# A change to a kernel

A Trainium2 kernel in raw Bass. Each change is traced through the code before it is run; then its result is given, and at the end why.

## The inputs

From the reference program:

~~~python
kernel_name = 'mk_gnn_resnorm_d4_gnn_r16_01fff4'
~~~

The reference program's inputs, by name, type and shape:

~~~text
x: float32 [6250, 128]
src: int32 [100000]
dst: int32 [100000]
edge_attr_3: float32 [100000, 3]
edge_weight: float32 [100000]
L0_gnn_W_att_w: float32 [128, 128]
L0_gnn_W_att_b: float32 [128]
L0_gnn_W1_w: float32 [128, 128]
L0_gnn_W1_b: float32 [128]
L0_gnn_W2_w: float32 [128, 128]
L0_gnn_W2_b: float32 [128]
L0_gnn_a: float32 [256, 1]
L1_gnn_Wq: float32 [128, 128]
L1_gnn_Wk: float32 [128, 128]
L1_gnn_Wv: float32 [128, 128]
L1_gnn_We: float32 [3, 4]
L1_gnn_Wo: float32 [128, 128]
L1_gnn_bo: float32 [128]
L1_gnn_Wm: float32 [256, 128]
L1_gnn_bm: float32 [128]
L2_gnn_We1: float32 [256, 64]
L2_gnn_be1: float32 [64]
L2_gnn_We2: float32 [64, 64]
L2_gnn_be2: float32 [64]
L2_gnn_Wn1: float32 [192, 128]
L2_gnn_bn1: float32 [128]
L2_gnn_Wn2: float32 [128, 128]
L2_gnn_bn2: float32 [128]
L3_gnn_W1: float32 [128, 128]
L3_gnn_b1: float32 [128]
L3_gnn_W2: float32 [128, 128]
L3_gnn_b2: float32 [128]
~~~

## The kernel

This version passes the check below. Parts that the changes do not touch are left out, as marked.

~~~python
import concourse.bass as bass
from concourse import mybir
from contextlib import ExitStack
F32 = mybir.dt.float32
BF16 = mybir.dt.bfloat16
I32 = mybir.dt.int32
U32 = mybir.dt.uint32
ALU = mybir.AluOpType
ACT = mybir.ActivationFunctionType
AX = mybir.AxisListType
P = 128
D = 128
N, E = 6250, 100000
ET = -(-E // P)
BT = 4
NT = -(-N // (P * BT)) * BT
NB = NT // BT
NP = NT * P
G = 4
RING = 4
USED = -(-N // P)
STEPS = -(-(ET + USED - 1) // (G * RING)) * G * RING
GROUPS = STEPS // G
ITERS = GROUPS // RING
SB = -(-STEPS // P)
COLS = SB * P
CG = 8
CRING = 12
CSLOTS = CG * CRING
# ... lines 30 to 33 left out
AW = 132
H, HD = 4, 32
EH = 64
PAD_DST = 1 << 20
SORT = 8 * P
SORT_TILES = SORT
KEY_TOP = 1 << 30
KEY_BITS = 13
KEY_PAD = 511.75
SCALE = float(HD) ** -0.5
# ... lines 44 to 46 left out
    def __init__(self, eng, sem, base=0):
        self.eng, self.sem, self.base, self.n = eng, sem, base, 0
# ... lines 49 to 51 left out
    def wait(self):
        self.eng.wait_ge(self.sem, self.base + self.n)
# ... lines 54 to 63 left out
def build(nc, x, edge_i, edge_f, W_att_w, W_att_b, W1_w, W1_b, W2_w, W2_b, a_vec,
# ... lines 65 to 67 left out
    with ctx:
        def sb(name, shape, dt=F32):
            return ctx.enter_context(nc.sbuf_tensor(name, shape, dt))
        early, early_sems = ExitStack(), []
        def sem(name, early_only=True):
            if early_only and early_sems is not None:
                early_sems.append(early.enter_context(nc.semaphore(name)))
                return early_sems[-1]
# ... lines 76 to 82 stand in the diff
        t4 = dram("table_gcn2", [NP, D])
        sorted_dram = dram("sorted_dram", [SORT_TILES, P])
        step2_slot_dram = nc.dram_tensor("step2_slot_dram", [COLS], I32, kind="Internal").ap()
        step2_node_dram = nc.dram_tensor("step2_node_dram", [COLS], I32, kind="Internal").ap()
# ... lines 87 to 94 left out
        ring = arena[:, NT * 3 * D // 2:NT * 3 * D // 2 + RING * G * 2 * D].rearrange("p (s d) -> p s d", s=RING * G)
        conv_ring = arena[:, 0:CSLOTS * D]
        ROW2 = 3 * EH // 2
        at = [CSLOTS * ROW2]
        mlp_ring = arena[:, 0:at[0]].bitcast(BF16)
        def arena_rows(words, rows=P):
# ... lines 101 to 106 left out
        dst_score = look[:, 0:NT, :].rearrange("p t c -> p (t c)").bitcast(F32)[:, 0:NP]
        dis = sb("dis", [P, NT])
        neg_max = sb("neg_max", [P, NT + G - 1])
# ... lines 110 to 116 stand in the diff
        ew_now = sb("ew_now", [P, RING * CG])
        bias_now = sb("bias_now", [P, RING, G * H])
        hot = sb("hot", [P, RING, G, P], BF16)
        hotf = sb("hotf", [P, RING, G, P])
        hotT = sb("hotT", [P, RING, G * P], BF16)
        wide = sb("wide", [P, RING, G, AW])
        lg = sb("lg", [P, RING, 2, G * H])
        small = sb("small", [P, RING, 8 * G])
        junk = sb("junk", [P, 2, G * D])
        put_i = sb("put_i", [P, RING, G], I32)
        iota_i = sb("iota_i", [P, P], I32)
        iota = sb("iota", [P, P])
        iota_b = sb("iota_b", [P, P], BF16)
        ident = sb("ident", [P, P])
        ident_b = sb("ident_b", [P, P], BF16)
# ... lines 132 to 137 stand in the diff
        eps = sb("eps", [P, 1])
# ... lines 139 to 164 left out
        ringf = ring[:, :, :].rearrange("p a b -> p (a b)")
        tA, tB, tC, tX, tN, tY = (ringf[:, n * BT * D:(n + 1) * BT * D].rearrange("p (t d) -> p t d", t=BT) for n in range(6))
        tT0 = ringf[:, 6 * BT * D:6 * BT * D + BT * AW].rearrange("p (t c) -> p t c", t=BT)
# ... lines 168 to 174 left out
        last_i = key[0:1, 0:ET].bitcast(I32)
        tabf = tab[:, :, :].rearrange("p t c -> p (t c)")
# ... lines 177 to 191 left out
        rel2 = tabf[:, keep:keep + COLS]
        dst2_t = tabf[:, keep + COLS:keep + 2 * COLS].bitcast(I32)
        pair = [ctx.enter_context(nc.psum_tensor(f"pair{n}", [P, 1024], F32)) for n in range(4)]
# ... lines 195 to 202 stand in the diff
        zeros2 = wide[0:1, :, :, :].rearrange("p a b c -> p (a b c)")[:, P + 2 * CG * EH:2 * P + 3 * CG * EH].bitcast(BF16)[:, 0:512]
        hot8 = hotf[:, :, :, :].rearrange("p a b c -> p (a b c)").rearrange("p (k u e) -> p k u e", k=2, u=CG)
        step_slot = hot[:, :, :, :].rearrange("p a b c -> p (a b c)").bitcast(I32)[0:1, 0:STEPS]
        step_offset = hotT[:, :, :].rearrange("p a b -> p (a b)").bitcast(I32)[0:1, 0:STEPS]
        zeros = wide[0:1, 0, :, :].rearrange("p u c -> p (u c)").bitcast(BF16)[:, 0:512]
        slot_i = sb("slot_i", [P, SB], I32)
        rounds = sem("gather_rounds", False)
        gathered = [sem(f"gathered{g}", False) for g in range(RING)]
        conv_gathered = [sem(f"conv_gathered{g}", False) for g in range(CRING)]
        conv_count = [0] * CRING
        slots_out = sem("slots_out", False)
        gcount = [0]
        v, s_, t_, q_ = nc.vector, nc.scalar, nc.tensor, nc.gpsimd
        loaded_dst, loaded_w, loaded_x = sem("loaded_dst"), sem("loaded_w"), sem("loaded_x")
        iota_made, const_made = sem("iota_made"), sem("const_made")
        prep_v = sem("prep_vector")
        node_out, steps_got, keys_done, tiles_done = sem("node_out"), sem("steps_got"), sem("keys_done"), sem("tiles_done")
# ... lines 220 to 225 stand in the diff
        with nc.Block() as block:
            @block.sync
            def _(sp):
                with nc.allow_non_contiguous_dma(reason="last dst of each tile, columns of biases"):
                    sp.dma_start(last_i[:, :], edge_i[:, 2 * P - 1:2 * P].rearrange("t one -> one t")).then_inc(loaded_dst, 16)
# ... lines 231 to 264 left out
                    sp.wait_ge(rows_cleared, 1)
                    for b in range(SB):
                        n = min(P, ET - b * P)
                        sp.dma_start(tile_rows[0:n, b, :, :].rearrange("p e r -> p (e r)"), edge_i[b * P:b * P + n, :]).then_inc(loaded_tiles, 16)
                    sp.wait_ge(tiles_done, 1)
                    sp.dma_start(step_node_dram.rearrange("(b p) -> p b", p=P), part_i[:, :]).then_inc(node_out, 16)
                    sp.wait_ge(node_out, 16)
                    sp.dma_start(step_node[:, :], step_node_dram.rearrange("(one s) -> one s", one=1)).then_inc(node_in, 16)
                    sp.wait_ge(slots_done, 1)
                    sp.dma_start(step_slot_dram.rearrange("(b p) -> p b", p=P), slot_i[:, :]).then_inc(slots_out, 16)
                sp.wait_ge(loaded_x, 16)
                sp.wait_ge(loaded_w, NW[0])
                sp.wait_ge(node_in, 16)
                sp.wait_ge(slots_out, 16)
            @block.gpsimd
            def _(pool):
                q_.iota(iota_i[:, :], pattern=[[1, P]], base=0, channel_multiplier=0).then_inc(iota_made, 1)
# ... lines 282 to 288 stand in the diff
                for b in range(SB):
                    at = bass.IndirectOffsetOnAxis(ap=put_i[:, :, :].rearrange("p a b -> p (a b)")[:, b:b + 1].bitcast(U32), axis=0)
                    q_.indirect_dma_start(got_i[:, b, :], None, edge_i, at).then_inc(steps_got, 16)
                    q_.indirect_dma_start(got_f[:, b, :], None, edge_f, at).then_inc(steps_got, 16)
# ... lines 293 to 295 left out
            def _(dve):
# ... lines 297 to 336 left out
                v.tensor_copy(slot_i[:, :], slot).then_inc(slots_done, 1)
                dve.wait_ge(loaded_tiles, 16 * SB)
                v.tensor_copy(tile_rows_f.rearrange("p (b r) -> p b r", b=SB), tile_rows[:, :, 0, :]).then_inc(tiles_ready, 1)
# ... lines 340 to 342 left out
                v.tensor_copy(part_i[:, :], small[:, 0, 0:SB]).then_inc(tiles_done, 1)
                ch(v.tensor_scalar(out=small[:, 3, 0:SB], in0=small[:, 2, 0:SB], scalar1=float(P), scalar2=None, op0=ALU.mult))
# ... lines 345 to 350 stand in the diff
                for b in range(SB):
                    last = v.tensor_scalar(out=got_if[:, b, P:2 * P], in0=got_if[:, b, P:2 * P],
                                           scalar1=small[:, 3, b:b + 1], scalar2=None, op0=ALU.subtract)
                last.then_inc(rows_ready, 1)
                for b in range(SB):
                    at = slice(b * P, (b + 1) * P)
# ... lines 357 to 413 left out
        def tiles(b):
            return bass.ds(b * BT, BT)
# ... lines 416 to 419 left out
        def place(k, g, placed, *columns):
            for now, every in columns + ((idx_now, src_i),):
                last = s_.copy(now[:, g * G:(g + 1) * G], every[:, bass.ds(k * G, G)])
            last.then_inc(placed, 1)
# ... lines 424 to 456 left out
        def normalize(ch, b, y, outs, std):
# ... lines 458 to 460 left out
            for u in range(BT):
                last = v.tensor_scalar(out=outs[u], in0=y[:, u, :], scalar1=mv[:, u, 0:1], scalar2=stat[:, u, 6:7],
                                       op0=ALU.subtract, op1=ALU.mult)
            return last
# ... lines 465 to 670 stand in the diff
        assert SHARE * NB <= COLS
        with nc.Block() as block:
            @block.gpsimd
            def _(pool):
                pool.sem_inc(x_T, 1)
                with pool.Fori(0, NB) as b:
                    pool.wait_ge(x_T, b + 1)
                    pool.sem_inc(rounds, 1)
                    q_.tensor_copy(tX[:, :, :], xs[:, tiles(b), :]).then_inc(x_staged, 1)
# ... lines 680 to 694 left out
            def _(act):
                with act.Fori(0, NB) as b:
                    act.wait_ge(x_T, b + 2)
                    s_.copy(rT[:, 0, :], bank[0][:, :]).then_inc(xT_kept, 1)
                    act.wait_ge(score_mm, b + 1)
                    s_.activation(dst_score[:, bass.ds(b * BT * P, BT * P)], bank[3][:, :], ACT.Identity, bias=wad[:, 1:2])
# ... lines 701 to 725 left out
            def _(sp):
# ... lines 727 to 776 stand in the diff
                    nodes = nodes_of(dve, regs, g)
                    dve.wait_ge(l0_placed, k + 1)
# ... lines 779 to 796 left out
                def back(i, g):
                    k = i * RING + g
                    nodes = nodes_of(dve, regs, g)
                    def add(u):
                        here = flat(acc[:, bass.ds(nodes[u], 1), 0:D + 2])
                        if u:
                            dve.wait_ge(l0_acc[u - 1], k + 1)
                        else:
                            dve.wait_ge(l0_sum, k + 1)
                            dve.wait_ge(l0_acc[G - 1], k + 2)
# ... lines 807 to 823 stand in the diff
             "hn", "c", "mixed", "prod", "prodT", "prodT_kept", "mm", "xn", "xnT", "xnT_kept", "kv_mm", "q_mm", "kv_kept", "q0",
# ... lines 825 to 991 left out
            def _(pool):
                with pool.Fori(0, ITERS) as i:
                    for g in range(RING):
                        gather(pool, i * RING + g, g, t1, 2 * D, l1_placed, t1_out)
# ... lines 996 to 1050 left out
                def turn(i, g):
                    pe.wait_ge(l1_hot, i * RING + g + 1)
                    for u in range(G):
                        last = t_.transpose(TR[:, :].bitcast(BF16)[:, u * P:(u + 1) * P], hot[:, g, u, :], ident_b[:, :])
                    last.then_inc(l1_hotT, 1)
# ... lines 1056 to 1164 left out
            def _(sp):
                for used in early_sems[0::4]:
                    sp.sem_clear(used)
            @block.scalar
            def _(act):
                for used in early_sems[1::4]:
                    act.sem_clear(used)
            @block.vector
            def _(dve):
                for used in early_sems[2::4]:
                    dve.sem_clear(used)
            @block.tensor
            def _(pe):
                for used in early_sems[3::4]:
                    pe.sem_clear(used)
# ... lines 1180 to 1421 left out
                def turn(k, g):
                    pe.wait_ge(l2_hot, k + 1)
                    at_least(pe, l2_hot_kept, k, 0)
                    for u in range(CG):
                        last = t_.transpose(TR.bitcast(BF16)[:, u * P:(u + 1) * P], hot_b8[:, g % 2, u, :], ident_b[:, :])
                    last.then_inc(l2_hotT, 1)
# ... lines 1428 to 1676 left out
                    def step(i, g, k):
                        act.wait_ge(summed, k + 1)
                        if not isinstance(k, int) or k + LAG + 1 < CTILE_GROUPS:
                            place_tiles(k + LAG + 1, (g + LAG + 1) % CRING)
                        place_steps(k + RING, g + RING).then_inc(placed, 1)
# ... lines 1682 to 1770 left out
            def _(act):
                with act.Fori(0, NB) as b:
                    act.wait_ge(n4_rT, b + 1)
                    s_.activation(rT[:, 0, :], bank[0][:, :], ACT.Relu, bias=bg1c[:, 0:1]).then_inc(n4_rT_kept, 1)
            @block.gpsimd
            def _(pool):
                pool.wait_ge(n4_own, NB)
                q_.memset(acc_all[:, :, :], 0.0)
            @block.sync
            def _(sp):
                sp.sem_inc(n4_kept, 1)
                with sp.Fori(0, NB) as b:
                    sp.wait_ge(n4_kept, b + 2)
                    sp.dma_start(t4.rearrange("(t p) c -> p t c", p=P)[:, tiles(b), :], tab[:, tiles(b), 0:D]).then_inc(t4_out, 16)
                sp.wait_ge(t4_out, 16 * NB)
# ... lines 1786 to 1811 left out
            def _(act):
                with act.Fori(0, NB) as b:
                    root(act, b, n5_var, n5_std)
# ... lines 1815 to 1827 left out
            def _(sp):
                with sp.Fori(0, NB) as b:
                    sp.wait_ge(n5_done, b + 1)
                    sp.dma_start(out.rearrange("(t p) c -> p t c", p=P)[:, tiles(b), :], tab[:, tiles(b), 0:D]).then_inc(n5_out, 16)
                sp.wait_ge(n5_out, 16 * NB)
# ... lines 1833 to 1857 left out
~~~

## The check

Each version is built for the chip and then run in the instruction-level simulator with its race detector on. The run must end, and the outputs must be finite and agree with the reference within bounds. A version can fail by a data race, a semaphore race, a deadlock, NaN or inf, wrong values, a read of memory that it has not written, or a refusal by the build. The simulator fills memory that was never written with NaN and refuses most reads of bytes that still belong to an earlier tile.

## Change 1, to the kernel above

~~~diff
--- before.py
+++ after.py
@@ -76,7 +76,7 @@
             return ctx.enter_context(nc.semaphore(name))
         def dram(name, shape):
             return nc.dram_tensor(name, shape, F32, kind="Internal").ap()
-        t0 = dram("table_attention", [NP, AW])
+        t0 = dram("table_attention", [NP, 2 * D])
         t1 = dram("table_key_value", [NP, 2 * D])
         t2 = nc.dram_tensor("table_edge_mlp", [NP, 3 * EH], BF16, kind="Internal").ap()
         t3 = dram("table_gcn1", [NP, D])
@@ -110,7 +110,7 @@
         src_i = sb("src_i", [P, COLS], I32)
         rel = sb("rel", [P, COLS])
         ew = sb("ew", [P, COLS])
-        key = sb("key", [P, COLS])
+        key = sb("key", [P, SORT])
         step_node = sb("step_node", [1, COLS], I32)
         idx_now = sb("idx_now", [P, CSLOTS], I32)
         rel_now = sb("rel_now", [P, CSLOTS])
@@ -132,6 +132,8 @@
         part_i = sb("part_i", [P, SB], I32)
         part = sb("part", [P, SB])
         sign = sb("sign", [P, 2])
+        part1 = sb("part1", [P, SB])
+        tiny = sb("tiny", [P, 4, SB])
         sign_i = sb("sign_i", [P, 1], I32)
         pick_last = sb("pick_last", [P, P])
         ones = sb("ones", [P, P])
@@ -195,8 +197,9 @@
         bank = [pair[n // 2][:, (n % 2) * 512:(n % 2 + 1) * 512] for n in range(8)]
         tile_rows = ringf[:, 0:2 * COLS].bitcast(I32).rearrange("p (b e r) -> p b e r", b=SB, e=2)
         tile_rows_f = ringf[:, 2 * COLS:3 * COLS]
-        sort_a = ringf[:, 2 * COLS:2 * COLS + SORT]
-        sort_b = ringf[:, 2 * COLS + SORT:2 * COLS + 2 * SORT]
+        pad_key = tile_rows_f.rearrange("p (b r) -> p b r", b=SB)
+        sort_a = hot[:, :, :, :].rearrange("p a b c -> p (a b c)").bitcast(F32)
+        sort_b = hotT[:, :, :].rearrange("p a b -> p (a b)").bitcast(F32)
         hot_b8 = hot[:, :, :, :].rearrange("p a b c -> p (a b c)").rearrange("p (k u e) -> p k u e", k=2, u=CG)
         hotT8 = hotT[:, :, :].rearrange("p a b -> p (a b)").rearrange("p (k e) -> p k e", k=2)
         s2 = wide[:, :, :, :].rearrange("p a b c -> p (a b c)")[:, P:P + 2 * CG * EH].rearrange("p (k e) -> p k e", k=2)
@@ -220,6 +223,7 @@
         rows_ready, rows_T, rows_kept = sem("rows_ready"), sem("rows_T"), sem("rows_kept")
         w_T, scratch_used, node_in = sem("w_T"), sem("scratch_used"), sem("node_in")
         tile_row_done, keys_T = sem("tile_row_done"), sem("keys_T")
+        sort_v, pick_made = sem("sort_vector"), sem("pick_made")
         rows_cleared, loaded_tiles, slots_done, tiles_ready, tiles_T = (
             sem("rows_cleared"), sem("loaded_tiles"), sem("slots_done"), sem("tiles_ready"), sem("tiles_T"))
         NW = [0]
@@ -282,7 +286,10 @@
                 q_.iota(part_i[:, :], pattern=[[P, SB]], base=0, channel_multiplier=1).then_inc(iota_made, 1)
                 q_.iota(src_i[0:1, 0:ET], pattern=[[1, ET]], base=0, channel_multiplier=0).then_inc(iota_made, 1)
                 q_.memset(ident[:, :], 0.0).then_inc(iota_made, 1)
-                pool.wait_ge(iota_made, 4)
+                q_.memset(pick_last[:, :], 0.0).then_inc(iota_made, 1)
+                pool.wait_ge(iota_made, 5)
+                q_.affine_select(out=pick_last[:, :], in_=pick_last[:, :], compare_op=ALU.not_equal, fill=1.0,
+                                 base=1 - P, pattern=[[0, P]], channel_multiplier=1).then_inc(pick_made, 1)
                 q_.affine_select(out=ident[:, :], in_=ident[:, :], compare_op=ALU.not_equal, fill=1.0,
                                  base=0, pattern=[[-1, P]], channel_multiplier=1).then_inc(const_made, 1)
                 pool.wait_ge(keys_done, 1)
@@ -345,6 +352,25 @@
                 dve.wait_ge(tiles_T, 1)
                 ch(v.tensor_copy(src_t[:, 0:512], bank[6][:, :]))
                 ch(v.tensor_copy(src_t[:, 512:COLS], bank[7][:, 0:COLS - 512]))
+                keys_i = key[:, 0:COLS].bitcast(I32).rearrange("p (b r) -> p b r", b=SB)
+                ch(v.tensor_scalar(out=keys_i, in0=tile_rows[:, :, 0, :], scalar1=KEY_BITS, scalar2=KEY_TOP,
+                                   op0=ALU.logical_shift_left, op1=ALU.bitwise_or))
+                ch(v.tensor_scalar(out=pad_key, in0=tile_rows[:, :, 1, :], scalar1=float(1 << KEY_BITS), scalar2=KEY_PAD, op0=ALU.is_ge, op1=ALU.mult))
+                ch(v.tensor_copy(sign_i[:, :], part[:, 0:1]))
+                ch(v.memset(key[:, COLS:SORT], KEY_PAD))
+                ch(v.tensor_scalar(out=part1[:, :], in0=part[:, :], scalar1=1.0, scalar2=None, op0=ALU.add))
+                ch.wait()
+                ch(v.tensor_tensor(out=keys_i, in0=keys_i, in1=tile_rows[:, :, 1, :], op=ALU.bitwise_or))
+                ch(v.tensor_scalar(out=sign_i[:, :], in0=sign_i[:, :], scalar1=1, scalar2=None, op0=ALU.bitwise_and))
+                ch.wait()
+                ch(v.tensor_tensor(out=key[:, 0:COLS], in0=key[:, 0:COLS], in1=tile_rows_f, op=ALU.max))
+                ch(v.tensor_copy(sign[:, 1:2], sign_i[:, :]))
+                ch.wait()
+                odd = key[:, :].rearrange("p (m h) -> p m h", h=2)[:, :, 1]
+                ch(v.tensor_scalar(out=odd, in0=odd, scalar1=-1.0, scalar2=None, op0=ALU.mult))
+                ch(v.tensor_scalar(out=sign[:, 0:1], in0=sign[:, 1:2], scalar1=-2.0, scalar2=1.0, op0=ALU.mult, op1=ALU.add))
+                ch.wait()
+                ch(v.tensor_scalar(out=sign[:, 1:2], in0=sign[:, 0:1], scalar1=-1.0, scalar2=None, op0=ALU.mult))
                 dve.wait_ge(steps_got, 32 * SB)
                 ch(v.tensor_copy(got_if, got_i))
                 ch.wait()
@@ -465,206 +491,6 @@
         def root(act, b, var, std):
             act.wait_ge(var, b + 1)
             s_.activation(stat[:, :, 6], mv[:, :, 1], ACT.Sqrt, bias=eps[:, 0:1]).then_inc(std, 1)
-        (sort_v, sort_rows, sort_T, sort_kept, sort_written, sort_last, sort_lastB, sort_steps, sort_got, sort_rel, sort_relT, sort_slots, sort_nodes,
-         sort_out, sort_iota, sort_pick) = (sem(f"sort_{n}") for n in (
-             "vector", "rows", "T", "kept", "written", "last", "last_spread", "steps", "got", "rel", "rel_T", "slots", "nodes", "out", "iota", "pick"))
-        TURNS = 15
-        with nc.Block() as block:
-            tile_iota_i = tabf[:, 0:SORT].bitcast(I32)
-            tile_iota = tabf[:, SORT:2 * SORT]
-            last_tile_i = tabf[:, 2 * SORT:3 * SORT].bitcast(I32)
-            last_tile = ringf[:, 0:SORT]
-            picked = ringf[:, SORT:SORT + COLS].bitcast(I32)
-            turned = []
-            @block.vector
-            def _(dve):
-                ch = Chain(dve, sort_v)
-                now, then = sort_a, sort_b
-                def ordered(a, b, lo, hi, swapped=None):
-                    for out, op in ((lo, ALU.min), (hi, ALU.max)):
-                        if swapped is None:
-                            ch(v.tensor_tensor(out=out, in0=a, in1=b, op=op))
-                        else:
-                            neg, plain = (b, a) if swapped else (a, b)
-                            ch(v.scalar_tensor_tensor(out=out, in0=neg, scalar=-1.0, in1=plain, op0=ALU.mult, op1=op))
-                def merge(source, out, d):
-                    x, y = (t.rearrange("p (m h d) -> p m h d", h=2, d=d) for t in (source, out))
-                    ordered(x[:, :, 0, :], x[:, :, 1, :], y[:, :, 0, :], y[:, :, 1, :])
-                def first_merge(source, out, k, limit):
-                    if 2 * k <= limit:
-                        x, y = (t.rearrange("p (m s h d) -> p m s h d", s=2, h=2, d=k // 2) for t in (source, out))
-                        for s in range(2):
-                            ordered(x[:, :, s, 0, :], x[:, :, s, 1, :], y[:, :, s, 0, :], y[:, :, s, 1, :], swapped=(s == 0))
-                    else:
-                        x, y = (t.rearrange("p (m h d) -> p m h d", h=2, d=k // 2) for t in (source, out))
-                        ordered(x[:, :, 0, :], x[:, :, 1, :], y[:, :, 0, :], y[:, :, 1, :], swapped=True)
-                keys_i = now[:, 0:COLS].bitcast(I32).rearrange("p (b r) -> p b r", b=SB)
-                pads = then[:, 0:COLS].rearrange("p (b r) -> p b r", b=SB)
-                ch(v.tensor_scalar(out=keys_i, in0=tile_rows[:, :, 0, :], scalar1=KEY_BITS, scalar2=KEY_TOP,
-                                   op0=ALU.logical_shift_left, op1=ALU.bitwise_or))
-                ch(v.tensor_scalar(out=pads, in0=tile_rows[:, :, 1, :], scalar1=float(1 << KEY_BITS), scalar2=KEY_PAD, op0=ALU.is_ge, op1=ALU.mult))
-                ch(v.tensor_copy(sign_i[:, :], part[:, 0:1]))
-                ch(v.memset(now[:, COLS:SORT], KEY_PAD))
-                ch.wait()
-                ch(v.tensor_tensor(out=keys_i, in0=keys_i, in1=tile_rows[:, :, 1, :], op=ALU.bitwise_or))
-                ch(v.tensor_scalar(out=sign_i[:, :], in0=sign_i[:, :], scalar1=1, scalar2=None, op0=ALU.bitwise_and))
-                ch.wait()
-                ch(v.tensor_tensor(out=now[:, 0:COLS], in0=now[:, 0:COLS], in1=then[:, 0:COLS], op=ALU.max))
-                ch(v.tensor_copy(sign[:, 1:2], sign_i[:, :]))
-                ch.wait()
-                odd = now.rearrange("p (m h) -> p m h", h=2)[:, :, 1]
-                ch(v.tensor_scalar(out=odd, in0=odd, scalar1=-1.0, scalar2=None, op0=ALU.mult))
-                ch(v.tensor_scalar(out=sign[:, 0:1], in0=sign[:, 1:2], scalar1=-2.0, scalar2=1.0, op0=ALU.mult, op1=ALU.add))
-                ch.wait()
-                ch(v.tensor_scalar(out=sign[:, 1:2], in0=sign[:, 0:1], scalar1=-1.0, scalar2=None, op0=ALU.mult))
-                k = 2
-                while k < SORT:
-                    ch.wait()
-                    first_merge(now, then, k, SORT)
-                    now, then = then, now
-                    d = k // 4
-                    while d:
-                        ch.wait()
-                        merge(now, then, d)
-                        now, then = then, now
-                        d //= 2
-                    k *= 2
-                half = SORT // 2
-                ch.wait()
-                ch(v.tensor_scalar(out=ringf[:, 0:half], in0=now[:, half:SORT], scalar1=sign[:, 1:2], scalar2=None, op0=ALU.mult))
-                ch.wait()
-                for out, op in ((then[:, 0:half], ALU.min), (then[:, half:SORT], ALU.max)):
-                    ch(v.scalar_tensor_tensor(out=out, in0=now[:, 0:half], scalar=sign[:, 0:1], in1=ringf[:, 0:half], op0=ALU.mult, op1=op))
-                now, then = then, now
-                d = half // 2
-                def merges(d):
-                    nonlocal now, then
-                    while d:
-                        ch.wait()
-                        merge(now, then, d)
-                        now, then = then, now
-                        d //= 2
-                def turn():
-                    nonlocal now, then
-                    ch.wait()
-                    turned.append((now, then))
-                    dve.sem_inc(sort_rows, 1)
-                    now, then = then, now
-                    dve.wait_ge(sort_kept, 2 * len(turned))
-                merges(d)
-                k = 2
-                while k <= P:
-                    turn()
-                    first_merge(now, then, k, P)
-                    now, then = then, now
-                    merges(k // 4)
-                    turn()
-                    merge(now, then, half)
-                    now, then = then, now
-                    merges(half // 2)
-                    k *= 2
-                turn()
-                assert len(turned) == TURNS
-                source = now
-                ch(v.tensor_scalar(out=dst2_t.rearrange("q (p b) -> q b p", b=SORT // P),
-                                   in0=source.bitcast(I32).rearrange("q (b p) -> q b p", p=P)[:, :, 0:COLS * P // SORT],
-                                   scalar1=(1 << KEY_BITS) - 1, scalar2=None, op0=ALU.bitwise_and))
-                ch(v.tensor_scalar(out=last_tile_i, in0=source.bitcast(I32), scalar1=KEY_BITS + 7, scalar2=63,
-                                   op0=ALU.logical_shift_right, op1=ALU.bitwise_and))
-                ch.wait()
-                v.tensor_copy(last_tile, last_tile_i).then_inc(sort_last, 1)
-                dve.wait_ge(sort_iota, 1)
-                ch(v.tensor_copy(tile_iota, tile_iota_i))
-                ch.wait()
-                dve.wait_ge(sort_lastB, 1)
-                keys2 = last_tile_i.bitcast(F32)
-                dve.wait_ge(sort_last, 1)
-                ch(v.tensor_add(keys2, tile_iota, pair[1][:, :]))
-                ch.wait()
-                ch(v.memset(tile_iota, 1.0))
-                ch.wait()
-                for b in range(SB):
-                    ch.wait()
-                    ch(v.scalar_tensor_tensor(out=tabf[:, 0:SORT], in0=keys2, scalar=part[:, b:b + 1], in1=tile_iota,
-                                              op0=ALU.is_lt, op1=ALU.mult, accum_out=small[:, 0, b:b + 1]))
-                ch.wait()
-                e, node = small[:, 1, 0:SB], small[:, 2, 0:SB]
-                ch(v.tensor_scalar(out=e, in0=small[:, 0, 0:SB], scalar1=float(ET - 1), scalar2=None, op0=ALU.min))
-                ch.wait()
-                v.tensor_copy(put_i[:, :, :].rearrange("p a b -> p (a b)")[:, 0:SB], e).then_inc(sort_steps, 1)
-                ch(v.tensor_sub(node, part[:, :], e))
-                ch.wait()
-                ch(v.tensor_scalar(out=small[:, 3, 0:SB], in0=node, scalar1=float(P), scalar2=None, op0=ALU.mult))
-                ch(v.tensor_scalar(out=node, in0=node, scalar1=float(NT - 1), scalar2=None, op0=ALU.min))
-                ch.wait()
-                v.tensor_copy(part_i[:, :], node).then_inc(sort_nodes, 1)
-                for m in (8 * CSLOTS, 4 * CSLOTS, 2 * CSLOTS, CSLOTS):
-                    ch(v.tensor_scalar(out=small[:, 3, SB:2 * SB], in0=e, scalar1=float(m), scalar2=float(-m), op0=ALU.is_ge, op1=ALU.mult))
-                    ch.wait()
-                    ch(v.tensor_add(e, e, small[:, 3, SB:2 * SB]))
-                    ch.wait()
-                v.tensor_copy(slot_i[:, :], e).then_inc(sort_slots, 1)
-                dve.wait_ge(sort_got, 16 * SB)
-                ch(v.tensor_scalar(out=picked, in0=picked, scalar1=KEY_BITS, scalar2=(1 << KEY_BITS) - 1,
-                                   op0=ALU.logical_shift_right, op1=ALU.bitwise_and))
-                ch.wait()
-                src2 = tabf[:, 0:COLS]
-                ch(v.tensor_copy(src2, picked))
-                ch.wait()
-                for b in range(SB):
-                    at = slice(b * P, (b + 1) * P)
-                    last = v.tensor_scalar(out=src2[:, at], in0=src2[:, at], scalar1=small[:, 3, b:b + 1], scalar2=None, op0=ALU.subtract)
-                last.then_inc(sort_rel, 1)
-                dve.wait_ge(sort_relT, 1)
-                v.tensor_copy(rel2[:, 0:512], bank[0])
-                ch(v.tensor_copy(rel2[:, 512:COLS], bank[1][:, 0:COLS - 512]))
-                ch.wait()
-            @block.tensor
-            def _(pe):
-                for n, (rows, _) in enumerate(turned):
-                    pe.wait_ge(sort_rows, n + 1)
-                    for b in range(SORT // P):
-                        last = t_.transpose(pair[0][:, b * P:(b + 1) * P], rows[:, b * P:(b + 1) * P], ident[:, :])
-                        if b % 4 == 3:
-                            last.then_inc(sort_T, 1)
-                pe.wait_ge(sort_pick, 1)
-                pe.wait_ge(sort_last, 1)
-                for h in range(2):
-                    last = t_.matmul(bank[2 + h][:, :], pick_last[:, :], last_tile[:, h * 512:(h + 1) * 512], start=True, stop=True)
-                last.then_inc(sort_lastB, 1)
-                pe.wait_ge(sort_rel, 1)
-                for b in range(SB):
-                    last = t_.transpose(bank[b // 4][:, b % 4 * P:(b % 4 + 1) * P], tabf[:, b * P:(b + 1) * P], ident[:, :])
-                last.then_inc(sort_relT, 1)
-            @block.scalar
-            def _(act):
-                for n, (_, columns) in enumerate(turned):
-                    for h in range(2):
-                        act.wait_ge(sort_T, 2 * n + h + 1)
-                        s_.copy(columns[:, h * 512:(h + 1) * 512], bank[h]).then_inc(sort_kept, 1)
-            @block.gpsimd
-            def _(pool):
-                q_.iota(tile_iota_i, pattern=[[1, SORT // P], [SORT // P, P]], base=0, channel_multiplier=0).then_inc(sort_iota, 1)
-                q_.memset(pick_last[:, :], 0.0).then_inc(sort_out, 1)
-                pool.wait_ge(sort_out, 1)
-                q_.affine_select(out=pick_last[:, :], in_=pick_last[:, :], compare_op=ALU.not_equal, fill=1.0,
-                                 base=1 - P, pattern=[[0, P]], channel_multiplier=1).then_inc(sort_pick, 1)
-                pool.wait_ge(sort_steps, 1)
-                pool.wait_ge(sort_written, 16)
-                for b in range(SB):
-                    at = bass.IndirectOffsetOnAxis(ap=put_i[:, :, :].rearrange("p a b -> p (a b)")[:, b:b + 1].bitcast(U32), axis=0)
-                    q_.indirect_dma_start(picked.bitcast(F32)[:, b * P:(b + 1) * P], None, sorted_dram, at).then_inc(sort_got, 16)
-            @block.sync
-            def _(sp):
-                final = turned[-1][0]
-                sp.wait_ge(sort_rows, TURNS)
-                sp.dma_start(sorted_dram.rearrange("(p t) e -> p (t e)", p=P), final).then_inc(sort_written, 16)
-                with nc.allow_non_contiguous_dma(reason="step tables"):
-                    sp.wait_ge(sort_nodes, 1)
-                    sp.dma_start(step2_node_dram.rearrange("(b p) -> p b", p=P), part_i[:, :]).then_inc(sort_out, 16)
-                    sp.wait_ge(sort_slots, 1)
-                    sp.dma_start(step2_slot_dram.rearrange("(b p) -> p b", p=P), slot_i[:, :]).then_inc(sort_out, 16)
-                sp.wait_ge(sort_out, 33)
         x_staged, x_T, xT_kept, t0_mm, t0_kept, score_mm, t0_out, t0_free, n0_v = (
             sem(f"n0_{n}") for n in ("x_staged", "x_T", "xT_kept", "t0_mm", "t0_kept", "score_mm", "t0_out", "t0_free", "vector"))
         SHARE = -(-STEPS // NB)
@@ -727,50 +553,182 @@
                 sp.sem_inc(t0_free, 1)
                 with sp.Fori(0, NB) as b:
                     sp.wait_ge(t0_kept, b + 2)
-                    sp.dma_start(t0.rearrange("(t p) c -> p t c", p=P)[:, tiles(b), :], tT0[:, :, :]).then_inc(t0_out, 16)
+                    sp.dma_start(t0.rearrange("(t p) c -> p t c", p=P)[:, tiles(b), 0:AW], tT0[:, :, :]).then_inc(t0_out, 16)
                     sp.wait_ge(t0_out, 16 * b + 16)
                     sp.sem_inc(t0_free, 1)
         l0_placed, l0_logit, l0_wide, l0_sum, l0_v, l0_p = (
             sem(f"l0_{n}") for n in ("placed", "logit", "wide", "sum", "vector", "prob"))
         l0_acc = [sem(f"l0_acc{u}") for u in range(G)]
+        (sort_rows, sort_T, sort_kept, sort_written, sort_last, sort_lastB, sort_steps, sort_got, sort_rel, sort_relT, sort_slots, sort_nodes,
+         sort_out) = (sem(f"sort_{n}") for n in (
+             "rows", "T", "kept", "written", "last", "last_spread", "steps", "got", "rel", "rel_T", "slots", "nodes", "out"))
+        turned, late = [], {}
+        def unrolled(step):
+            for k in range(GROUPS):
+                step(k // RING, k % RING, min(k, RING), min(GROUPS - 1 - k, RING))
         with nc.Block() as block:
-            @block.gpsimd
-            def _(pool):
-                with pool.Fori(0, ITERS) as i:
-                    for g in range(RING):
-                        gather(pool, i * RING + g, g, t0, AW, l0_placed, t0_out)
-            @block.scalar
-            def _(act):
-                for k in range(RING):
-                    place(k, k, l0_placed, (rel_now, rel), (ew_now, ew))
-                with act.Fori(0, ITERS) as i:
-                    for g in range(RING):
-                        k = i * RING + g
-                        act.wait_ge(l0_logit, k + 1)
-                        s_.activation(small[:, g, 0:G], lg[:, g, 1, 0:G], ACT.Exp).then_inc(l0_p, 1)
-                        s_.copy(wide[:, g, :, D + 1], ew_now[:, g * G:(g + 1) * G])
-                        act.wait_ge(l0_p, k + 1)
-                        for u in range(G):
-                            last = s_.activation(wide[:, g, u, 0:D + 1], ring[:, g * G + u, 0:D + 1], ACT.Identity,
-                                                 scale=small[:, g, u:u + 1])
-                        last.then_inc(l0_wide, 1)
-                        act.wait_ge(l0_wide, k + 1)
-                        place(k + RING, g, l0_placed, (rel_now, rel), (ew_now, ew))
-            @block.tensor
-            def _(pe):
-                with pe.Fori(0, ITERS) as i:
-                    for g in range(RING):
-                        k = i * RING + g
-                        pe.wait_ge(l0_wide, k + 1)
-                        pe.wait_ge(l0_acc[G - 1], k + 1)
-                        for u in range(G):
-                            last = t_.matmul(bank[2 * (g % 2) + u // 2][:, (u % 2) * AW:(u % 2) * AW + D + 2],
-                                             hotf[:, g, u, :], wide[:, g, u, 0:D + 2], start=True, stop=True)
-                        last.then_inc(l0_sum, 1)
             @block.vector
             def _(dve):
                 regs = node_regs(dve, "l0_node", RING)
-                def step(i, g, past):
+                now_at = [0]
+                def sorting():
+                    ch = Chain(dve, sort_v)
+                    now, then, other = key[:, :], sort_a, sort_b
+                    def ordered(a, b, lo, hi, negated=None):
+                        for out, op in ((lo, ALU.min), (hi, ALU.max)):
+                            if negated is None:
+                                ch(v.tensor_tensor(out=out, in0=a, in1=b, op=op))
+                            else:
+                                neg, plain = (b, a) if negated else (a, b)
+                                ch(v.scalar_tensor_tensor(out=out, in0=neg, scalar=-1.0, in1=plain, op0=ALU.mult, op1=op))
+                    def merge(source, out, d):
+                        x, y = (t.rearrange("p (m h d) -> p m h d", h=2, d=d) for t in (source, out))
+                        ordered(x[:, :, 0, :], x[:, :, 1, :], y[:, :, 0, :], y[:, :, 1, :])
+                    def first_merge(source, out, k, limit):
+                        if 2 * k <= limit:
+                            x, y = (t.rearrange("p (m s h d) -> p m s h d", s=2, h=2, d=k // 2) for t in (source, out))
+                            for s in range(2):
+                                ordered(x[:, :, s, 0, :], x[:, :, s, 1, :], y[:, :, s, 0, :], y[:, :, s, 1, :], negated=(s == 0))
+                        else:
+                            x, y = (t.rearrange("p (m h d) -> p m h d", h=2, d=k // 2) for t in (source, out))
+                            ordered(x[:, :, 0, :], x[:, :, 1, :], y[:, :, 0, :], y[:, :, 1, :], negated=True)
+                    def turn():
+                        ch.wait()
+                        turned.append((now_at[0], now, then))
+                        dve.sem_inc(sort_rows, 1)
+                    half = SORT // 2
+                    k = 2
+                    while k < SORT:
+                        ch.wait()
+                        first_merge(now, then, k, SORT)
+                        now, then, other = then, (other if k == 2 else now), None
+                        yield
+                        d = k // 4
+                        while d:
+                            ch.wait()
+                            merge(now, then, d)
+                            now, then = then, now
+                            yield
+                            d //= 2
+                        k *= 2
+                    ch.wait()
+                    ch(v.tensor_scalar(out=key[:, 0:half], in0=now[:, half:SORT], scalar1=sign[:, 1:2], scalar2=None, op0=ALU.mult))
+                    ch.wait()
+                    for out, op in ((then[:, 0:half], ALU.min), (then[:, half:SORT], ALU.max)):
+                        ch(v.scalar_tensor_tensor(out=out, in0=now[:, 0:half], scalar=sign[:, 0:1], in1=key[:, 0:half], op0=ALU.mult, op1=op))
+                    now, then = then, now
+                    yield
+                    d = half // 2
+                    while d:
+                        ch.wait()
+                        merge(now, then, d)
+                        now, then = then, now
+                        if d > 1:
+                            yield
+                        d //= 2
+                    k = 2
+                    while k <= P:
+                        turn()
+                        now, then = then, now
+                        yield
+                        yield
+                        dve.wait_ge(sort_kept, 2 * len(turned))
+                        first_merge(now, then, k, P)
+                        now, then = then, now
+                        d = k // 4
+                        while d:
+                            yield
+                            ch.wait()
+                            merge(now, then, d)
+                            now, then = then, now
+                            d //= 2
+                        turn()
+                        now, then = then, now
+                        yield
+                        yield
+                        dve.wait_ge(sort_kept, 2 * len(turned))
+                        merge(now, then, half)
+                        now, then = then, now
+                        d = half // 2
+                        while d:
+                            yield
+                            ch.wait()
+                            merge(now, then, d)
+                            now, then = then, now
+                            d //= 2
+                        k *= 2
+                    turn()
+                    now, then = then, now
+                    yield
+                    yield
+                    dve.wait_ge(sort_kept, 2 * len(turned))
+                    columns = now.bitcast(I32)
+                    last_i = key[:, :].bitcast(I32)
+                    ch(v.tensor_scalar(out=dst2_t.rearrange("q (p b) -> q b p", b=SORT // P),
+                                       in0=columns.rearrange("q (b p) -> q b p", p=P)[:, :, 0:COLS * P // SORT],
+                                       scalar1=(1 << KEY_BITS) - 1, scalar2=None, op0=ALU.bitwise_and))
+                    yield
+                    ch(v.tensor_scalar(out=last_i, in0=columns, scalar1=KEY_BITS + 7, scalar2=63,
+                                       op0=ALU.logical_shift_right, op1=ALU.bitwise_and))
+                    yield
+                    by_block = dict(b=SORT // P)
+                    ch.wait()
+                    dve.wait_ge(sort_written, 16)
+                    v.tensor_tensor(out=then.rearrange("q (b p) -> q b p", **by_block), in0=last_i.rearrange("q (b p) -> q b p", **by_block),
+                                    in1=iota[:, 1:1 + SORT // P].unsqueeze(2).to_broadcast([P, SORT // P, P]), op=ALU.add).then_inc(sort_last, 1)
+                    late["last"] = (now_at[0], then)
+                    yield
+                    yield
+                    dve.wait_ge(sort_lastB, 1)
+                    ch(v.scalar_tensor_tensor(out=key[:, :].rearrange("q (b p) -> q b p", **by_block),
+                                              in0=iota[:, :].unsqueeze(1).to_broadcast([P, SORT // P, P]), scalar=float(SORT // P),
+                                              in1=pair[3][:, :].rearrange("q (b p) -> q b p", **by_block), op0=ALU.mult, op1=ALU.add))
+                    counts, e, node, base = (tiny[:, n, :] for n in range(4))
+                    for b in range(SB):
+                        yield
+                        ch.wait()
+                        ch(v.scalar_tensor_tensor(out=now, in0=key[:, :], scalar=part1[:, b:b + 1], in1=key[:, :],
+                                                  op0=ALU.is_lt, op1=ALU.min, accum_out=counts[:, b:b + 1]))
+                    yield
+                    ch.wait()
+                    ch(v.tensor_scalar(out=e, in0=counts, scalar1=float(ET - 1), scalar2=None, op0=ALU.min))
+                    ch.wait()
+                    v.tensor_copy(put_i[:, :, :].rearrange("p a b -> p (a b)")[:, 0:SB], e).then_inc(sort_steps, 1)
+                    ch(v.tensor_sub(node, part[:, :], e))
+                    yield
+                    ch.wait()
+                    ch(v.tensor_scalar(out=base, in0=node, scalar1=float(P), scalar2=None, op0=ALU.mult))
+                    ch(v.tensor_scalar(out=node, in0=node, scalar1=float(NT - 1), scalar2=None, op0=ALU.min))
+                    ch.wait()
+                    v.tensor_copy(part_i[:, :], node).then_inc(sort_nodes, 1)
+                    for m in (8 * CSLOTS, 4 * CSLOTS, 2 * CSLOTS, CSLOTS):
+                        yield
+                        ch(v.tensor_scalar(out=counts, in0=e, scalar1=float(m), scalar2=float(-m), op0=ALU.is_ge, op1=ALU.mult))
+                        ch.wait()
+                        ch(v.tensor_add(e, e, counts))
+                        ch.wait()
+                    v.tensor_copy(slot_i[:, :], e).then_inc(sort_slots, 1)
+                    late["steps"] = now_at[0]
+                    yield
+                    picked = key[:, 0:COLS].bitcast(I32)
+                    dve.wait_ge(sort_got, 16 * SB)
+                    ch(v.tensor_scalar(out=picked, in0=picked, scalar1=KEY_BITS, scalar2=(1 << KEY_BITS) - 1,
+                                       op0=ALU.logical_shift_right, op1=ALU.bitwise_and))
+                    ch.wait()
+                    src2 = then[:, 0:COLS]
+                    ch(v.tensor_copy(src2, picked))
+                    ch.wait()
+                    for b in range(SB):
+                        at = slice(b * P, (b + 1) * P)
+                        last = v.tensor_scalar(out=src2[:, at], in0=src2[:, at], scalar1=base[:, b:b + 1], scalar2=None, op0=ALU.subtract)
+                    last.then_inc(sort_rel, 1)
+                    late["rel"] = src2
+                    dve.wait_ge(sort_relT, 1)
+                    v.tensor_copy(rel2[:, 0:512], bank[4])
+                    ch(v.tensor_copy(rel2[:, 512:COLS], bank[5][:, 0:COLS - 512]))
+                    ch.wait()
+                sort = sorting()
+                def step(i, g, past, left):
                     k = i * RING + g
                     ch = Chain(dve, l0_v, 2 * k)
                     add = back(*later(i, g, -2)) if past >= 2 else lambda u: None
@@ -807,17 +765,99 @@
                         v.tensor_add(here, here, bank[2 * (g % 2) + u // 2][:, (u % 2) * AW:(u % 2) * AW + D + 2]).then_inc(l0_acc[u], 1)
                     return add
                 def step_and_load(i, g, past, left):
-                    step(i, g, past)
+                    step(i, g, past, left)
                     if left:
                         j, h = later(i, g, 1)
                         load_nodes(dve, regs, j * RING + h, h)
+                    if past >= 2:
+                        now_at[0] = i * RING + g
+                        next(sort, None)
                 dve.sem_inc(l0_acc[G - 1], 2)
                 load_nodes(dve, regs, 0, 0)
-                edge_rounds(dve, step_and_load)
+                unrolled(step_and_load)
                 for g in range(RING - 2, RING):
                     add = back(ITERS - 1, g)
                     for u in range(G):
                         add(u)
+                for _ in sort:
+                    pass
+            @block.gpsimd
+            def _(pool):
+                with pool.Fori(0, ITERS) as i:
+                    for g in range(RING):
+                        gather(pool, i * RING + g, g, t0, D + 2, l0_placed, t0_out)
+                pool.wait_ge(sort_steps, 1)
+                pool.wait_ge(sort_written, 16)
+                for b in range(SB):
+                    at = bass.IndirectOffsetOnAxis(ap=put_i[:, :, :].rearrange("p a b -> p (a b)")[:, b:b + 1].bitcast(U32), axis=0)
+                    q_.indirect_dma_start(key[:, b * P:(b + 1) * P], None, sorted_dram, at).then_inc(sort_got, 16)
+            @block.sync
+            def _(sp):
+                sp.wait_ge(sort_rows, len(turned))
+                sp.dma_start(sorted_dram.rearrange("(p t) e -> p (t e)", p=P), turned[-1][1]).then_inc(sort_written, 16)
+                with nc.allow_non_contiguous_dma(reason="step tables"):
+                    sp.wait_ge(sort_nodes, 1)
+                    sp.dma_start(step2_node_dram.rearrange("(b p) -> p b", p=P), part_i[:, :]).then_inc(sort_out, 16)
+                    sp.wait_ge(sort_slots, 1)
+                    sp.dma_start(step2_slot_dram.rearrange("(b p) -> p b", p=P), slot_i[:, :]).then_inc(sort_out, 16)
+                sp.wait_ge(sort_out, 32)
+            @block.scalar
+            def _(act):
+                turns = {at: (n, columns) for n, (at, _, columns) in enumerate(turned)}
+                def keep_turned(n, columns):
+                    for h in range(2):
+                        act.wait_ge(sort_T, 2 * n + h + 1)
+                        s_.copy(columns[:, h * 512:(h + 1) * 512], bank[4 + h]).then_inc(sort_kept, 1)
+                def step(i, g, past, left):
+                    k = i * RING + g
+                    act.wait_ge(l0_logit, k + 1)
+                    s_.activation(small[:, g, 0:G], lg[:, g, 1, 0:G], ACT.Exp).then_inc(l0_p, 1)
+                    s_.copy(wide[:, g, :, D + 1], ew_now[:, g * G:(g + 1) * G])
+                    act.wait_ge(l0_p, k + 1)
+                    for u in range(G):
+                        last = s_.activation(wide[:, g, u, 0:D + 1], ring[:, g * G + u, 0:D + 1], ACT.Identity,
+                                             scale=small[:, g, u:u + 1])
+                    last.then_inc(l0_wide, 1)
+                    act.wait_ge(l0_wide, k + 1)
+                    if k + RING < GROUPS:
+                        place(k + RING, g, l0_placed, (rel_now, rel), (ew_now, ew))
+                    if k in turns:
+                        keep_turned(*turns[k])
+                for k in range(RING):
+                    place(k, k, l0_placed, (rel_now, rel), (ew_now, ew))
+                unrolled(step)
+            @block.tensor
+            def _(pe):
+                turns = {at: (n, rows) for n, (at, rows, _) in enumerate(turned)}
+                def turn(n, rows):
+                    pe.wait_ge(sort_rows, n + 1)
+                    for b in range(SORT // P):
+                        last = t_.transpose(pair[2][:, b * P:(b + 1) * P], rows[:, b * P:(b + 1) * P], ident[:, :])
+                        if b % 4 == 3:
+                            last.then_inc(sort_T, 1)
+                def spread_last(last_tile):
+                    pe.wait_ge(pick_made, 1)
+                    pe.wait_ge(sort_last, 1)
+                    for h in range(2):
+                        last = t_.matmul(bank[6 + h], pick_last[:, :], last_tile[:, h * 512:(h + 1) * 512], start=True, stop=True)
+                    last.then_inc(sort_lastB, 1)
+                def step(i, g, past, left):
+                    k = i * RING + g
+                    pe.wait_ge(l0_wide, k + 1)
+                    pe.wait_ge(l0_acc[G - 1], k + 1)
+                    for u in range(G):
+                        last = t_.matmul(bank[2 * (g % 2) + u // 2][:, (u % 2) * AW:(u % 2) * AW + D + 2],
+                                         hotf[:, g, u, :], wide[:, g, u, 0:D + 2], start=True, stop=True)
+                    last.then_inc(l0_sum, 1)
+                    if k in turns:
+                        turn(*turns[k])
+                    if k == late["last"][0]:
+                        spread_last(late["last"][1])
+                unrolled(step)
+                pe.wait_ge(sort_rel, 1)
+                for b in range(SB):
+                    last = t_.transpose(bank[4 + b // 4][:, b % 4 * P:(b % 4 + 1) * P], late["rel"][:, b * P:(b + 1) * P], ident[:, :])
+                last.then_inc(sort_relT, 1)
         gcount[0] += ITERS
         (n1_hn, n1_c, n1_mixed, n1_prod, n1_prodT, n1_prodT_kept, n1_mm, n1_xn, n1_xnT, n1_xnT_kept, n1_kv_mm, n1_q_mm, n1_kv_kept, n1_q0,
          n1_cx, n1_q_rest, n1_q1, n1_split, t1_out, t1_free, n1_copied, n1_v, n1_deg, n1_dis, n1_var, n1_std) = (sem(f"n1_{n}") for n in (
~~~

### Trace

1. The hunks, in order.
- `t0` pitch goes from AW=132 to 256. `key` grows from COLS to SORT. `part1` and `tiny` are new. `sort_a`/`sort_b` move from `ringf` to `hot`/`hotT`. `pad_key` views `tile_rows_f`.
- `pick_made` is new, and `sort_v` is now created before the first block. Pool builds `pick_last` in preparation. DVE builds the keys and signs there.
- The separate sort block goes. Its work becomes the generator `sorting()`, advanced by DVE inside layer 0. The PE turns use pair[2], and the spread uses pair[3].
- Layer 0 is unrolled on DVE, ACT and PE. Pool keeps its `Fori`, gathers D+2 columns, and afterwards does the sort's indirect DMAs.

2. Sizes. ET=782, USED=49, so STEPS=832, GROUPS=208, ITERS=52, SB=7, COLS=896, SORT=1024. `hot` holds 4*4*128=2048 bf16, which is 1024 words, and `hotT` the same. Both fit SORT exactly. The printed PE step of layer 0 reads `hotf`, not `hot`. Further uses in the left-out lines cannot be checked.

3. Key building. Who writes `key` before `ordered` reads it? `keys_i` covers 0:896 and `memset(key[:, COLS:SORT], KEY_PAD)` covers the rest. `pad_key` overwrites `tile_rows_f` after `dve.wait_ge(tiles_T, 1)`, so PE has finished its transposes. The `ch.wait()` lines separate each write from its reader. Covered.

4. `pick_last` is cleared as the fifth `iota_made` increment and `pool.wait_ge(iota_made, 5)` precedes `affine_select`. PE waits for `pick_made`. Closed.

5. Gather. The store now goes to `[:, tiles(b), 0:AW]`, and columns 0..129 are read. All are written. The body of `gather` is left out, so its handling of a width below the pitch cannot be checked.

6. Banks. The layer's matmuls use banks 0 to 3, since `2 * (g % 2) + u // 2` is at most 3. Turns use 4 and 5, the spread 6 and 7. Two engines never meet in one bank there without `sort_T`, `sort_kept`, `sort_lastB` or `sort_relT`.

7. Does the count formula change value? Old key: b+8p+last, compared with `part`. New: last+(b+1), plus 8p, compared with `part1`. Both sides are one larger. `min(is_lt, key)` gives 1 or 0 because the key is at least 1. The count is unchanged.

8. First turn. DVE raises `sort_rows` in its advance at step k and waits for `sort_kept` two advances later, at k+2. PE does the turn in its step k, which needs `l0_wide` k+1 and `l0_acc[G - 1]` k+1. The latter starts at 2 and DVE adds step k-2 in step k. Both are met without anything from k+1. ACT copies in its own step k. No cycle arises here. The first swap leaves `now`=sort_a and `then`=sort_b, with `key` free as scratch, and `ch.wait()` precedes each turn, so ACT may write `columns`.

9. Where does the generator stand at each step? DVE calls `next(sort, None)` where `past >= 2`, so for k=2..207, 206 calls. Call n happens at k=n+1. Yields:
- `while k < SORT`: k=2,4,...,512 give 1+2+...+9=45.
- The cross-half stage: 1, total 46.
- d=256..1 with a yield where d>1: 8, total 54.
- Seven trips for k=2..128: each has 2 after the first turn, log2(k)-1 in the small merges, 2 after the second turn and 9 for d=256..1. That is 7*13+21=112, total 166.
- Final turn: 2, total 168. `dst2_t`: 169. `last_i`: 170. After `sort_last`: 2, total 172.
- Seven counting yields: 179. Before `e`: 180. After `put_i`: 181. Four for m: 185. After `late["steps"]`: 186.

10. So call 187 happens at k=188 and executes `dve.wait_ge(sort_got, 16 * SB)`, that is 112, inside the unrolled loop. The final `for _ in sort: pass` does not get this part. Who raises `sort_got`? Only Pool's `indirect_dma_start(key[:, b * P:(b + 1) * P], None, sorted_dram, at)`, and these stand after `with pool.Fori(0, ITERS) as i:`, which issues the gathers for all k up to 207.

11. Can Pool finish those gathers while DVE is held at the end of step 188? ACT places group k+4 in its step k, `place(k + RING, g, l0_placed, ...)`, after `act.wait_ge(l0_logit, k + 1)`. With DVE through step 188, ACT gets through step 188 and has placed group 192. Group 193 needs ACT step 189, which needs `l0_logit` at 190, a step DVE has not begun. `gather` receives `l0_placed`, the signal that group k's indices are placed. Its lines are left out, but the indices come from `idx_now`, whose slot is filled by `place`, so the gather cannot validly run earlier. Pool stops at group 193 and never reaches `pool.wait_ge(sort_steps, 1)`.

12. Is there a second hold at the same place? After `sort_got`, DVE waits for `sort_relT`. PE raises it only after `unrolled(step)`, so after step 207, which waits for `l0_wide` 208. ACT raises that after `l0_logit` 208, from DVE step 207. DVE would stand in step 188. This cycle uses only printed waits and holds whatever `gather` does. Queues execute in program order on DVE and ACT, and PE keeps matmuls in order, so no later instruction can slip past; the Trainium skill's PSUM page states strict FIFO for the ScalarE and VectorE queues and program order for MATMULs.

13. Is an earlier stop or race visible? `dve.wait_ge(sort_written, 16)` needs SP after 15 turns. `len(turned)` is 2*7+1=15 and SP waits for nothing else, so it passes. `then` is by then the rows buffer that the DMA read, and the wait covers its reuse. `sort_lastB` is asked two advances after `late["last"]` and PE serves it in that same recorded step. `key` is overwritten by Pool only after `sort_steps`, behind the counting reads. These close.

14. Weighing. The left-out `gather` and space totals leave a little doubt. The cycle DVE step 188 → PE after step 207 → ACT step 207 → DVE step 207 exists on every schedule, and the Pool cycle is met just before it. The forecast is that the run stops in layer 0 with DVE, ACT, PE and Pool waiting on each other.

Verdict before the run: it deadlocks (chance of passing: 4 in 100).

### Result

The version deadlocked.

~~~text
DeadlockException: Deadlock detected!
simulate(): machine quiescent with 28 timeline(s) still parked — deadlock:
  core 0 I-17151: parked on SemWait { wait: SyncWait { sync_type: semaphore, id: 169, ant_name: Some("sort_got"), wait_mode: sem_ge_imm, wait_value: Some(112), wait_reg: None }, receive_overhead_ns: 7 }
  core 0 I-18892: parked on SemWait { wait: SyncWait { sync_type: semaphore, id: 152, ant_name: Some("l0_placed"), wait_mode: sem_ge_reg, wait_value: None, wait_reg: Some("Pool_tmp_18889") }, receive_overhead_ns: 8 }
  core 0 I-21316: parked on SemWait { wait: SyncWait { sync_type: semaphore, id: 153, ant_name: Some("l0_logit"), wait_mode: sem_ge_imm, wait_value: Some(190), wait_reg: None }, receive_overhead_ns: 8 }
[cut]
~~~

## Trying a fix

Steps 10 to 12 found it. DVE is parked on `sort_got` for 112, ACT on `l0_logit` for 190 and Pool on `l0_placed`; the remaining message is cut. The generator's part after `late["steps"]` must run only after the unrolled loop, where `for _ in sort: pass` can finish it.

~~~diff
--- before.py
+++ after.py
@@ -772,5 +772,6 @@
                     if past >= 2:
                         now_at[0] = i * RING + g
-                        next(sort, None)
+                        if "steps" not in late:
+                            next(sort, None)
                 dve.sem_inc(l0_acc[G - 1], 2)
                 load_nodes(dve, regs, 0, 0)
~~~

Call 186, at step 187, sets `late["steps"]`; the gate holds back the rest until all 208 groups are issued. Pool can then leave its `Fori` and raise `sort_got`, and PE can reach `sort_rel` and answer `sort_relT`. No count or space changes, and every recorded turn and the spread come before call 186. The remaining risk is a fault hidden by the stop, in the moved buffers or the left-out users of `hot` and `hotT`. Chance of passing: 82 in 100.

The patched version stopped with an error in the simulator.

~~~text
RuntimeError: Attempt to update semaphore #169 n5_done but it's being used by a software dma
~~~

### A second try, on top of the first

The first fault is gone: the run gets past the `sort_got` wait and its software DMAs, and a fault that the deadlock hid now shows. The message names number 169 `n5_done`; in the first message 169 was `sort_got`. The indirect DMAs that Pool issues raise `sort_got` through `sem(name)`, which enters it in `early`. Its number is likely freed after the `sem_clear` block, and `n5_done` then takes it. Clearing the value does not end the software DMA's hold on it. The change moved the `sort_` names behind the `n0_` and `l0_` ones, which gave `sort_got` a number that is reused. A repair can keep that number out of reuse, as `gather_rounds` and `gathered{g}` do with `False`. `steps_got` has the same form, but the change leaves its place alone and the passing kernel carries it.

~~~diff
--- before.py
+++ after.py
@@ -561,5 +561,5 @@
         l0_acc = [sem(f"l0_acc{u}") for u in range(G)]
         (sort_rows, sort_T, sort_kept, sort_written, sort_last, sort_lastB, sort_steps, sort_got, sort_rel, sort_relT, sort_slots, sort_nodes,
-         sort_out) = (sem(f"sort_{n}") for n in (
+         sort_out) = (sem(f"sort_{n}", n != "got") for n in (
              "rows", "T", "kept", "written", "last", "last_spread", "steps", "got", "rel", "rel_T", "slots", "nodes", "out"))
         turned, late = [], {}
~~~

`sort_got` keeps its place in the order of creation but is no longer freed, so `n5_done` must take another number. One fewer number can be reused, and names created from `n5_done` on likely shift by one, towards neighbours raised by engines or by the queue of `sp`. A shift onto `steps_got` or a shortage of semaphores is the risk, along with wrong values, which the stopped run had not yet compared. Chance of passing: 82 in 100.

The patched version passed the check.

The pass confirms both patches together, in simulation, not on a chip. The first alone moved the run past the deadlock; it cures that, and no overlap that could have run is lost. The second keeps one semaphore out of reuse. That the new place in the order made `sort_got` reused, and when its number is freed, is a guess at left-out lines. Creating the `sort_` names before the `n0_` ones, as before, may be another place to mend; it was not run.

## Why change 1 failed

The deciding rule comes from the code: an engine blocked in its program never reaches its later instructions, so a wait inside the layer cannot rest on work that another engine reaches only through later steps of the waiting engine. Before the change, the sort had a block of its own before layer 0, in which Pool had no layer gathers to finish first. A chip would hang too (not run), because the cycle lies in the kernel's own semaphores. The debugging page of the Trainium skill lists unsatisfiable waits as a cause of hangs.

The second fault has another rule, which is read from the simulator's message: a semaphore number that the simulator still counts as used by a software DMA is not free for every reuse, and its update as `n5_done` was refused. The lines that update `n5_done` are left out, and whether a chip would meet this fault is not shown. In the printed lines, `gathered` and `conv_gathered`, whose names point to gathers, are created with `False` and so stay out of `early`.

The trace in hindsight. Steps 9 to 12 decided it, and they hold. The doubt over `gather` in step 11 is settled in part: Pool is indeed parked on `l0_placed`. The second hold, in step 12, was never reached; the patched version does not have it, since that wait now follows the last layer step. Step 5 rested on the left-out body of `gather`, and step 2 left other uses of `hot` open; the patched version passes with both as the change made them. Step 1 lists the moved sort work, but the trace does not follow where the `sort_` semaphores are now created, and the deadlock hid that fault.

To carry over. When work is interleaved into an unrolled loop by a generator, count its yields to find the step at which each wait falls, and check that the engine raising that semaphore can reach the increment without later steps of the same loop. When semaphores are created in a new order, check also which of their numbers are reused and whether a software DMA has raised them.
